# Transformer layer: rotary attention, then gated token-shift feed-forward, 32 sequences

A Trainium2 kernel in raw Bass, and a series of changes to it. Each change is traced through the code, then its result is given.

The kernel pipelines 32 sequences over five queues. Each queue runs `step(b, par)` with its own prologue, a 13-trip loop of two steps, and an epilogue, and one step holds work for several neighbouring sequences. The rotated q and k are split into high and low parts, stored to `parts_scratch`, and loaded back as 48-row stacks in `q_st` and `k_st`, double-buffered by sequence parity, with two further rows for the row maximum. The tensor queue computes `score` tiles for row maxima seven units ahead of the `score_T` tiles that are exponentiated, and it places the dense products in between. Order between queues comes from semaphores, most of whose targets `Seq.count` derives from the sequence number.

## The inputs

The reference program's inputs, by name, type and shape:

~~~text
L0_attn_x: float32 [32, 512, 256]
L0_attn_Wq: float32 [256, 256]
L0_attn_Wk: float32 [256, 256]
L0_attn_Wv: float32 [256, 256]
L0_attn_Wu: float32 [256, 256]
L0_attn_bu: float32 [256]
L0_ffn_W_r: float32 [256, 256]
L0_ffn_W_k: float32 [256, 256]
L0_ffn_W_v: float32 [256, 256]
L0_ffn_mu_r: float32 [256]
L0_ffn_mu_k: float32 [256]
~~~

## The kernel

This version passes the check below. Parts that the changes do not touch are left out, as marked.

~~~python
from contextlib import ExitStack
import concourse.bass as bass
from concourse import mybir
ALU = mybir.AluOpType
ACT = mybir.ActivationFunctionType
AX = mybir.AxisListType
F32 = mybir.dt.float32
F32R = mybir.dt.float32r
BF16 = mybir.dt.bfloat16
P = 128
B, T, C = 32, 512, 256
H, D = 16, 16
HALF = D // 2
CB = C // P
TC = T // P
GH = 4
NG = H // GH
UNITS = NG * TC
SCORES = UNITS * GH
LEAD = 7
COPIES = 3
SROWS = COPIES * D
MROWS = 2
PAIRS = H // 2
VW = D + 1
SLOTS = 2
EPS = 1e-5
FIRST, LAST = -3, B + 1
LOOP_FROM, LOOP_PAIRS = 2, 13
CONSTS = 7
LOOP_TO = LOOP_FROM + 2 * LOOP_PAIRS
class Seq:
    def __init__(self, add, i=None):
        self.add, self.i = add, i
    def plus(self, d):
        return Seq(self.add + d, self.i)
    def active(self):
        return self.i is not None or 0 <= self.add < B
    def index(self, eng):
        return self.add if self.i is None else eng.snap(self.i * 2 + self.add)
    def has(self, per, n):
        return self.i is not None or per * self.add + n > 0
    def count(self, per, n):
        if self.i is None:
            return min(max(per * self.add + n, 0), per * B)
        assert per * self.add + n > 0
        return self.i * (2 * per) + (per * self.add + n)
def layer_kernel(nc, x, wq, wk, wv, wu, bu, w_r, w_k, w_v, mu_r, mu_k, cos_t, sin_t, out):
    scratch = nc.dram_tensor("parts_scratch", [2, 2, 2 * D, H * T], F32)
    with ExitStack() as ctx:
        def sb(name, shape, dt=F32):
            return ctx.enter_context(nc.sbuf_tensor(name, shape, dt))
        def sem(name):
            return ctx.enter_context(nc.semaphore(name))
        ident = sb("ident", [P, P])
        WEIGHTS = ("q", "k", "v", "u", "r", "fk", "fv")
# ... lines 57 to 98 left out
        f_hi = sb("f_hi", [P, CB, T], F32R)
        f_lo = sb("f_lo", [P, CB, T], F32R)
        gate = sb("gate", [P, TC, C])
        st_ps = ctx.enter_context(nc.psum_tensor("st_ps", [P, 2, T], F32))
        s_ps = ctx.enter_context(nc.psum_tensor("s_ps", [P, 2, T], F32))
        pv_ps = ctx.enter_context(nc.psum_tensor("pv_ps", [P, 2, T], F32))
        d_ps = ctx.enter_context(nc.psum_tensor("d_ps", [P, 2, T], F32))
        w_qk_in, w_in, c_in, ident_ok, const_ok = sem("w_qk_in"), sem("w_in"), sem("c_in"), sem("ident_ok"), sem("const_ok")
        wT_ready, w_hi_done, wT_done = sem("wT_ready"), sem("w_hi_done"), sem("wT_done")
        x_in, xres_in, parts_out, stack_in = sem("x_in"), sem("xres_in"), sem("parts_out"), sem("stack_in")
        mrow_in, attn_in, out_stored = sem("mrow_in"), sem("attn_in"), sem("out_stored")
        st_ready, s_ready, pv_done = sem("st_ready"), sem("s_ready"), sem("pv_done")
        xT_ready, qk_ready, v_ready = sem("xT_ready"), sem("qk_ready"), sem("v_ready")
        mt_ready, wu_ready, yT_ready = sem("mt_ready"), sem("wu_ready"), sem("yT_ready")
        k_ready, r_ready, o_ready = sem("k_ready"), sem("r_ready"), sem("o_ready")
        exp_done, xn_done, xnT_done = sem("exp_done"), sem("xn_done"), sem("xnT_done")
        v_done, hi_done = sem("v_done"), sem("hi_done")
        yn_done, ynT_done = sem("yn_done"), sem("ynT_done")
        xnT_split = sem("xnT_split")
# ... lines 118 to 131 left out
        JOBS = [("O", -2, 1, gated, 2, 2), ("V", 1, 0, v_done, 2, 1), ("M", 0, 1, msplit, 8, 4),
# ... lines 133 to 141 left out
        NUMBER = {(name, n): k for k, (name, _, n, *_) in enumerate(JOBS)}
        BANK = {job: k % 2 for job, k in NUMBER.items()}
        DENSE = ["O1", "V0", "V1", "XT", "WU0", "WU1", "Q0", "Q1", "YT", "K0", "K1", "FK0", "FK1", "R0", "R1", "O0"]
        MAX_T = {1: (0, 1), 5: (0, 2), 9: (0, 3), 13: (1, 0)}
# ... lines 146 to 156 left out
        def weight_bank(w):
            return (d_ps, st_ps, s_ps, pv_ps)[w // 2][:, w % 2, :]
        def steps(eng, body, first=FIRST):
            for b in range(first, LOOP_FROM):
                body(Seq(b), b % 2)
            with eng.Fori(0, LOOP_PAIRS) as i:
                for par in range(2):
                    body(Seq(LOOP_FROM + par, i), par)
            for b in range(LOOP_TO, LAST + 1):
                body(Seq(b), b % 2)
        def first(s):
            return s.i is None and s.add == 0
        def head_at(p):
            return PAIRS * (p % 2) + p // 2
        def row_max_at(b, u, j):
            n = GH * (u + LEAD) + j
            return (b, n) if n < SCORES else (b.plus(1), n - SCORES)
        def max_place(n):
            pair, half, qc = n // 8, 1 - n % 2, n % 8 // 2
            return half, pair, qc
        block = ctx.enter_context(nc.Block())
        @block.sync
        def _(sp):
            sp.dma_start(xn[:, :, :], x[0].rearrange("(c p) d -> p c d", p=P)).then_inc(x_in, 16)
            for w, src in enumerate((wq, wk, wv, wu, w_r, w_k, w_v)):
                dst, src = probs[:, w // GH, w % GH, :], src.rearrange("(o p) c -> p o c", p=P)
                if WEIGHTS[w] != "u":
                    sp.dma_start(dst.rearrange("p (o c) -> p o c", o=CB), src).then_inc(w_qk_in if w < 2 else w_in, 16)
                    continue
                for e in range(2):
                    for o in range(CB):
                        sp.dma_start(dst.rearrange("p (o i e c) -> p o i e c", o=CB, i=CB, e=2)[:, :, o, e, :],
                                     src.rearrange("p o (e i c) -> p o e i c", e=2, i=CB)[:, :, e, o, :]).then_inc(w_in, 16)
            sp.dma_start(cos_sb[:, :], cos_t).then_inc(c_in, 16)
            sp.dma_start(sin_sb[:, :], sin_t).then_inc(c_in, 16)
            sp.dma_start(bu_sb[:, :], bu.rearrange("(a c) -> a c", a=1).to_broadcast([P, C])).then_inc(c_in, 16)
            for n, mu in enumerate((mu_r, mu_k)):
                for o in range(CB):
                    sp.dma_start(mu_sb[:, n, o:o + 1],
                                 mu[o * P:(o + 1) * P].rearrange("(p a) -> p a", a=1)).then_inc(c_in, 16)
            def carry_wait(b):
                if b.i is not None:
                    sp.sem_inc(sp_passed, 1)
            def step(b, par):
                def store_out():
                    s = b.plus(-2)
                    if s.active():
                        n = s.index(sp)
                        sp.wait_ge(out_done, s.count(2, 2))
                        carry_wait(b)
                        sp.dma_start(out[n].rearrange("(c p) d -> p c d", p=P),
                                     gate[:, :, :]).then_inc(out_stored, 16)
                def load_stacks(go):
                    s = b.plus(1)
                    if not s.active():
                        return
                    if go == 0:
                        sp.wait_ge(parts_out, s.count(32, 32))
                        carry_wait(b)
                        if b.plus(-1).has(SCORES, SCORES):
                            sp.wait_ge(st_ready, b.plus(-1).count(SCORES, SCORES))
                    n = 1 - par
                    for half in range(2):
                        row, cols = 64 * half, slice(half * PAIRS * T, (half + 1) * PAIRS * T)
                        src_q, src_k = scratch[n, 0][:, cols], scratch[n, 1][:, cols]
                        twice = bass.AP(src_q.tensor, src_q.offset, [[H * T, D], [0, 2], [1, PAIRS * T]])
                        both = bass.AP(src_k.tensor, src_k.offset, [[H * T, D], [D * H * T, 2], [1, PAIRS * T]])
                        if go == 0:
                            pieces = ((q_st[n], row, 2 * D, twice), (k_st[n], row, 2 * D, both))
                        else:
                            pieces = ((q_st[n], row + 2 * D, D, src_q[D:2 * D]), (k_st[n], row + 2 * D, D, src_k[0:D]))
                        for dst, at, count, src in pieces:
                            sp.dma_start(dst[at:at + count, :, :].bitcast(F32).rearrange("p h t -> p (h t)"),
                                         src).then_inc(stack_in, 16)
                def move_attn(s, g):
                    if not s.active():
                        return
                    sp.wait_ge(attn_done, s.count(4, g + 1))
                    carry_wait(b)
                    if g == 0:
                        if s.plus(-1).has(2, 2):
                            sp.wait_ge(wu_ready, s.plus(-1).count(2, 2))
                    for j in range(GH):
                        row = P * (g // 2) + 64 * (j % 2) + D * (2 * (g % 2) + j // 2)
                        sp.dma_start(attnT[row % P:row % P + D, row // P, :],
                                     attn[32 * j:32 * j + D, :]).then_inc(attn_in, 16)
                def move_max(s, g):
                    if not s.active():
                        return
                    sp.wait_ge(msplit, s.count(8, 2 * g + 2))
                    dst = q_st[(s.add) % 2]
                    for half in range(2):
                        for m in range(MROWS):
                            row = 64 * half + SROWS + m
                            sp.dma_start(dst[row:row + 1, 2 * g:2 * g + 2, :].bitcast(F32)
                                         .rearrange("p h (c t) -> p (h c) t", c=TC),
                                         mparts[half * 2 * TC:(half + 1) * 2 * TC, m, :].bitcast(F32)).then_inc(mrow_in, 16)
                def load_residual():
                    if b.active():
                        n = b.index(sp)
                        if b.plus(-2).has(2, 2):
                            sp.wait_ge(out_done, b.plus(-2).count(2, 2))
                        carry_wait(b)
                        sp.dma_start(y[par][:, :, :], x[n].rearrange("(c p) d -> p c d", p=P)).then_inc(xres_in, 16)
                def load_x():
                    s = b.plus(3)
                    if s.active():
                        n = s.index(sp)
                        sp.wait_ge(xT_ready, b.plus(2).count(2, 2))
                        carry_wait(b)
                        sp.dma_start(xn[:, :, :], x[n].rearrange("(c p) d -> p c d", p=P)).then_inc(x_in, 16)
                def store_parts(s, half, t):
                    if s.active():
                        sp.wait_ge(sub2, s.count(2, t + 1))
                        carry_wait(b)
                        if s.plus(-2).has(128, 128):
                            sp.wait_ge(stack_in, s.plus(-2).count(128, 128))
                        sp.dma_start(scratch[half, t].rearrange("(k r i) (h c) -> (i h) (k r) c", k=2, r=2, h=H),
                                     parts[:, t, :, :, :].bitcast(F32).rearrange("p k r c -> p (k r) c")).then_inc(parts_out, 16)
                move_attn(b.plus(-1), 3)
                move_max(b, 1)
                store_out()
                store_parts(b.plus(1), 1 - par, 1)
                load_stacks(0)
                load_x()
                load_residual()
                move_max(b, 2)
                load_stacks(1)
                move_attn(b, 0)
                move_max(b, 3)
                move_attn(b, 1)
                move_max(b.plus(1), 0)
                move_attn(b, 2)
                store_parts(b.plus(2), par, 0)
            steps(sp, step, FIRST + 1)
            sp.wait_ge(out_stored, 16 * B)
        @block.gpsimd
        def _(pool):
            nc.gpsimd.memset(ident[:, :], 0.0).then_inc(ident_ok, 1)
# ... lines 296 to 298 left out
            pool.wait_ge(ident_ok, 2)
            nc.gpsimd.memset(mhalf[:, :], -0.5).then_inc(const_ok, 1)
            pool.wait_ge(const_ok, 1)
            def step(b, par):
                def finish():
                    s = b.plus(-2)
                    if s.active():
                        for n in range(2):
                            pool.wait_ge(gated, s.count(2, n + 1))
                            t = gate[:, 2 * n:2 * n + 2, :]
                            nc.gpsimd.tensor_tensor(t, t, y[par][:, 2 * n:2 * n + 2, :], ALU.add).then_inc(out_done, 1)
                def add_bu():
                    s = b.plus(-1)
                    if s.active():
                        pool.wait_ge(xres_in, s.count(16, 16))
                        nc.gpsimd.tensor_tensor(y[1 - par][:, :, :], y[1 - par][:, :, :],
                                                bu_sb[:, :].rearrange("p (a c) -> p a c", a=1)
                                                .to_broadcast([P, TC, C]), ALU.add).then_inc(bu_added, 1)
                def rope_mults(t, r):
                    s = b.plus(2)
                    if s.active() and not first(s):
                        k = 6 * t + 2 * r
                        pool.wait_ge(qk_done, s.count(4, 2 * t + r + 1))
                        if r == 0:
                            if s.plus(-1).has(32, 32):
                                pool.wait_ge(parts_out, s.plus(-1).count(32, 32))
                            nc.gpsimd.tensor_tensor(rot[:, t, 1, :], rope_t[:, 0, :], sin_sb[:, :],
                                                    ALU.mult).then_inc(rope_step, 1)
# ... lines 327 to 335 left out
                def rope_sums(t):
                    s = b.plus(2)
                    if s.active() and not first(s):
                        pool.wait_ge(rope_step, s.count(12, 6 * t + 3))
                        nc.gpsimd.tensor_tensor(rot[:, t, 1, :], rot[:, t, 1, :], rope_t[:, 0, :],
                                                ALU.add).then_inc(rope_step, 1)
                        pool.wait_ge(rope_step, s.count(12, 6 * t + 4))
                        nc.gpsimd.tensor_tensor(rot[:, t, 0, :], rot[:, t, 0, :], rope_t[:, 1, :],
                                                ALU.subtract).then_inc(rope_step, 1)
                def low_parts(t):
                    s = b.plus(2)
                    if s.active() and not first(s):
                        pool.wait_ge(hi_done, s.count(2, t + 1))
                        nc.gpsimd.tensor_tensor(parts[:, t, 1, :, :], rot[:, t, :, :], parts[:, t, 0, :, :],
                                                ALU.subtract).then_inc(sub2, 1)
                def difference(o):
                    s = b.plus(-1)
                    if s.active():
                        pool.wait_ge(ynT_done, s.count(2, o + 1))
                        if s.plus(-1).has(2, o + 1):
                            pool.wait_ge(r_lo_done, s.plus(-1).count(2, o + 1))
                        nc.gpsimd.tensor_tensor(xrT[:, o, :], ynT[:, o, 1:T + 1], ynT[:, o, 0:T],
                                                ALU.subtract).then_inc(diff_done, 1)
                def low_r(o):
                    s = b.plus(-1)
                    if s.active():
                        pool.wait_ge(r_hi_done, s.count(2, o + 1))
                        nc.gpsimd.tensor_tensor(r_lo[:, o, :], xrT[:, o, :], r_hi[:, o, :],
                                                ALU.subtract).then_inc(r_lo_done, 1)
                def low_a(o):
                    s = b.plus(-1)
                    if s.active():
                        pool.wait_ge(a_hi_done, s.count(2, o + 1))
                        nc.gpsimd.tensor_tensor(f_lo[:, o, :], attnT[:, o, :], f_hi[:, o, :],
                                                ALU.subtract).then_inc(a_lo_done, 1)
                def low_f(k, o):
                    s = b.plus(-1)
                    if s.active():
                        pool.wait_ge(f_hi_done, s.count(4, 2 * k + o + 1))
                        nc.gpsimd.tensor_tensor(f_lo[:, o, :], mixT[:, o, :], f_hi[:, o, :],
                                                ALU.subtract).then_inc(f_lo_done, 1)
                def scales(s, n, stat, scale, ve, mean, rs, nm):
                    if s.active():
                        a, z = 2 * n, 2 * n + 2
                        pool.wait_ge(stat, s.count(6, 3 * n + 3))
                        nc.gpsimd.tensor_tensor(rs[:, a:z], ve[:, a:z], mhalf[:, :], ALU.pow).then_inc(scale, 1)
                        pool.wait_ge(scale, s.count(4, 2 * n + 1))
                        nc.gpsimd.tensor_tensor(nm[:, a:z], mean[:, a:z], rs[:, a:z], ALU.mult).then_inc(scale, 1)
                def square(o):
                    s = b.plus(-1)
                    if s.active():
                        pool.wait_ge(relu_done, s.count(2, o + 1))
                        nc.gpsimd.tensor_tensor(mixT[:, o, :], mixT[:, o, :], mixT[:, o, :], ALU.mult).then_inc(ksq_done, 1)
# ... lines 389 to 415 left out
            for n in range(2):
                pool.wait_ge(const_ok, 3 * n + 1)
                nc.gpsimd.memset(v_ext[n][:, :, :], 1.0).then_inc(const_ok, 1)
                for half in range(2):
                    pool.wait_ge(const_ok, 3 * n + 2 + half)
                    nc.gpsimd.memset(k_st[n][64 * half + 32:64 * half + 64, :, :].bitcast(F32), 1.0).then_inc(const_ok, 1)
            pool.wait_ge(const_ok, 7)
            nc.gpsimd.memset(ynT[:, :, 0:1], 0.0).then_inc(const_ok, 1)
            pool.wait_ge(const_ok, 8)
            pool.wait_ge(c_in, 16 * CONSTS)
            steps(pool, step, FIRST + 1)
        @block.scalar
        def _(act):
            def step(b, par):
                def v_evac(n):
                    s = b.plus(1)
                    if s.active():
                        act.wait_ge(v_ready, s.count(2, n + 1))
                        if b.plus(-1).has(UNITS, UNITS):
                            act.wait_ge(pv_done, b.plus(-1).count(UNITS, UNITS))
                        nc.scalar.activation(
                            v_ext[1 - par][:, 2 * n:2 * n + 2, 0:H * VW].rearrange("p c (h d) -> p c h d", h=H)[:, :, :, 0:D],
                            d_ps[:, BANK["V", n], :].rearrange("p (c h d) -> p c h d", c=2, h=H), ACT.Copy).then_inc(v_done, 1)
                def xT_evac(n):
                    s = b.plus(2)
                    if s.active():
                        act.wait_ge(xT_ready, s.count(2, n + 1))
                        if s.plus(-1).has(2, 2):
                            act.wait_ge(v_ready, s.plus(-1).count(2, 2))
                        nc.scalar.activation(xnT_hi[:, n, :], d_ps[:, BANK["XT", n], :], ACT.Copy).then_inc(xnT_done, 1)
                def yT_evac(n):
                    s = b.plus(-1)
                    if s.active():
                        act.wait_ge(yT_ready, s.count(2, n + 1))
                        if s.plus(-1).has(4, 4):
                            act.wait_ge(shift_done, s.plus(-1).count(4, 4))
                        if b.has(NG, 1):
                            act.wait_ge(attn_done, b.count(NG, 1))
                        nc.scalar.activation(ynT[:, n, 1:T + 1], d_ps[:, BANK["YT", n], :], ACT.Copy).then_inc(ynT_done, 1)
                def norm1(c):
                    s = b.plus(2)
                    if s.active():
                        act.wait_ge(ln1_scale, s.count(4, 2 * (c // 2) + 2))
                        nc.scalar.activation(xn[:, c, :], xn[:, c, :], ACT.Identity, scale=rs1[:, c:c + 1],
                                             bias=nm1[:, c:c + 1]).then_inc(xn_done, 1)
                def norm2(n):
                    s = b.plus(-1)
                    if s.active():
                        act.wait_ge(ln2_scale, s.count(4, 2 * n + 2))
                        if s.plus(-1).has(4, 4):
                            act.wait_ge(f_lo_done, s.plus(-1).count(4, 4))
                        for c in (2 * n, 2 * n + 1):
                            nc.scalar.activation(yn[:, c, :], y[1 - par][:, c, :], ACT.Identity, scale=rs2[:, c:c + 1],
                                                 bias=nm2[:, c:c + 1]).then_inc(yn_done, 1)
                def qk_evac(t, r):
                    s = b.plus(2)
                    if s.active():
                        act.wait_ge(qk_ready, s.count(4, 2 * t + r + 1))
                        if s.has(12, 6 * t):
                            act.wait_ge(rope_step, s.count(12, 6 * t))
                        nc.scalar.activation(rope_t[:, r, :], d_ps[:, BANK["QK"[t], r], :],
                                             ACT.Copy).then_inc(qk_done, 1)
                def high(t):
                    s = b.plus(2)
                    if s.active():
                        act.wait_ge(rope_step, s.count(12, 6 * t + 6))
                        nc.scalar.activation(parts[:, t, 0, :, :], rot[:, t, :, :], ACT.Copy).then_inc(hi_done, 1)
                def relu(n):
                    s = b.plus(-1)
                    if s.active():
                        act.wait_ge(k_ready, s.count(2, n + 1))
                        act.wait_ge(f_lo_done, s.count(4, n + 1))
                        nc.scalar.activation(mixT[:, n, :], d_ps[:, BANK["FK", n], :], ACT.Relu).then_inc(relu_done, 1)
                def high_r(o):
                    s = b.plus(-1)
                    if s.active():
                        act.wait_ge(shift_done, s.count(4, 3 + o))
                        if s.plus(-1).has(2, 2):
                            act.wait_ge(r_ready, s.plus(-1).count(2, 2))
                        nc.scalar.activation(r_hi[:, o, :], xrT[:, o, :], ACT.Copy).then_inc(r_hi_done, 1)
                def high_a(o):
                    s = b.plus(-1)
                    if s.active():
                        act.wait_ge(attn_in, s.count(64 * NG, 64 * 2 * (o + 1)))
                        if s.plus(-1).has(2, 2):
                            act.wait_ge(o_ready, s.plus(-1).count(2, 2))
                        nc.scalar.activation(f_hi[:, o, :], attnT[:, o, :], ACT.Copy).then_inc(a_hi_done, 1)
                def high_f(k, o):
                    s = b.plus(-1)
                    if not s.active():
                        return
                    if k == 0:
                        act.wait_ge(shift_done, s.count(4, 1 + o))
                        act.wait_ge(wu_ready, s.count(2, 2))
                    else:
                        act.wait_ge(ksq_done, s.count(2, o + 1))
                        act.wait_ge(k_ready, s.count(2, 2))
                    nc.scalar.activation(f_hi[:, o, :], mixT[:, o, :], ACT.Copy).then_inc(f_hi_done, 1)
                def tanh(n):
                    s = b.plus(-1)
                    if s.active():
                        act.wait_ge(r_ready, s.count(2, n + 1))
                        if s.has(16, 0):
                            act.wait_ge(out_stored, s.count(16, 0))
                        nc.scalar.activation(gate[:, 2 * n:2 * n + 2, :].rearrange("p c d -> p (c d)"),
                                             d_ps[:, BANK["R", n], :], ACT.Tanh, scale=0.5).then_inc(tanh_done, 1)
# ... lines 522 to 524 left out
                          (3, 1): [(high_a, 1)], (3, 2): [(xT_evac, 0)], (3, 3): [(xT_evac, 1)],
                          (6, 0): [(norm2, 0)], (6, 3): [(qk_evac, 0, 0)],
                          (7, 2): [(norm2, 1)], (7, 3): [(qk_evac, 0, 1)], (8, 2): [(yT_evac, 0)],
                          (8, 3): [(yT_evac, 1)], (9, 3): [(qk_evac, 1, 0)], (10, 0): [(high_f, 0, 0)],
                          (10, 1): [(high_f, 0, 1)], (11, 1): [(high, 0)], (10, 3): [(qk_evac, 1, 1)],
                          (11, 0): [(high_r, 0)], (11, 3): [(relu, 0)], (12, 0): [(high_r, 1)],
                          (12, 3): [(relu, 1)], (13, 1): [(high_f, 1, 0)], (13, 3): [(tanh, 0)],
                          (14, 0): [(high_f, 1, 1)], (14, 3): [(tanh, 1)],
                          (15, 2): [(high, 1)]}
                for u in range(UNITS):
                    for j in range(GH):
                        if b.active():
                            n = GH * u + j
                            act.wait_ge(st_ready, b.count(SCORES, n + 1))
                            if j == 0:
                                if b.has(UNITS, u - SLOTS + 1):
                                    act.wait_ge(pv_done, b.count(UNITS, u - SLOTS + 1))
                            nc.scalar.activation(probs[:, u % SLOTS, j, :], st_ps[:, n % 2, :], ACT.Exp,
                                                 scale=float(D) ** -0.5).then_inc(exp_done, 1)
# ... lines 544 to 547 left out
        def _(dve):
            def turned_weight(w, name):
# ... lines 550 to 552 left out
                def places(tile):
                    for o in range(CB):
                        for i in range(CB):
                            if name in ("q", "k"):
                                yield (src[:, o, i, :].rearrange("p (h i r) -> p r i h", i=HALF, r=2),
                                       tile[:, i, :].rearrange("p (r i h) -> p r i h", r=2, h=H)[:, :, :, o * 8:o * 8 + 8])
                            else:
                                yield src[:, o, i, :], tile[:, i, o * P:(o + 1) * P]
                for block, dst in places(w_hi[name]):
                    nc.vector.tensor_scalar(dst, block, scale, None, ALU.mult).then_inc(w_hi_done, 1)
                dve.wait_ge(w_hi_done, 4 * w + 4)
                for (block, dst), (_, high) in zip(places(w_lo[name]), places(w_hi[name])):
# ... lines 565 to 567 left out
                ins.then_inc(wT_done, 1)
            def step(b, par):
                def row_max(u, qc):
                    s, n = row_max_at(b, u, qc)
                    if s.active():
                        half, pair, chunk = max_place(n)
                        col = GH * TC * (pair // 2) + 2 * TC * half + TC * (pair % 2) + chunk
                        dve.wait_ge(s_ready, s.count(SCORES, n + 1))
                        nc.vector.tensor_reduce(mx[:, col:col + 1], s_ps[:, n % 2, :], AX.X, ALU.max).then_inc(max_done, 1)
                def split_max(s, g, half):
# ... lines 578 to 580 left out
                    if half == 0:
                        dve.wait_ge(mt_ready, s.count(4, g + 1))
                        if s.has(64 * NG, 64 * g):
                            dve.wait_ge(mrow_in, s.count(64 * NG, 64 * g))
                        nc.vector.tensor_scalar(mparts[:, 0, :], m, -1.0, None, ALU.mult).then_inc(msplit, 1)
                    else:
                        dve.wait_ge(msplit, s.count(8, 2 * g + 1))
# ... lines 588 to 639 left out
                def stats1_of(n, stage):
                    s = b.plus(3)
                    if s.active():
                        if stage == 0:
                            dve.wait_ge(x_in, s.count(16, 16))
                        layer_stats(s, n, stage, ln1_stat, xn, stats1, mv1, ve1, mean1, xn_done)
                def stats2_of(n, stage):
                    s = b.plus(-1)
                    if s.active():
                        if stage == 0:
                            dve.wait_ge(res_done, s.count(2, n + 1))
                        layer_stats(s, n, stage, ln2_stat, y[1 - par], stats2, mv2, ve2, mean2, yn_done)
                def split_xnT(n):
                    s = b.plus(2)
                    if s.active():
                        dve.wait_ge(xnT_done, s.count(2, n + 1))
                        nc.vector.tensor_tensor(xnT_lo[:, n, :], d_ps[:, BANK["XT", n], :], xnT_hi[:, n, :],
                                                ALU.subtract).then_inc(xnT_split, 1)
# ... lines 658 to 668 left out
                def gate_v(s, n):
                    if s.active():
                        dve.wait_ge(o_ready, s.count(2, n + 1))
                        dve.wait_ge(tanh_done, s.count(2, n + 1))
                        t = gate[:, 2 * n:2 * n + 2, :].rearrange("p c d -> p (c d)")
                        nc.vector.scalar_tensor_tensor(out=t, in0=t, scalar=1.0, in1=d_ps[:, BANK["O", n], :],
                                                       op0=ALU.add, op1=ALU.mult).then_inc(gated, 1)
                def first_rope(t):
# ... lines 677 to 686 left out
                    nc.vector.tensor_tensor(rope_t[:, 1, :], rope_t[:, 1, :], sin_sb[:, :], ALU.mult).then_inc(rope_step, 1)
                    nc.vector.tensor_tensor(rot[:, t, 1, :], rot[:, t, 1, :], rope_t[:, 0, :], ALU.add).then_inc(rope_step, 1)
                    dve.wait_ge(rope_step, k + 4)
                    nc.vector.tensor_tensor(rot[:, t, 0, :], rot[:, t, 0, :], rope_t[:, 1, :],
                                            ALU.subtract).then_inc(rope_step, 1)
                def first_low(t):
                    if not first(b.plus(2)):
                        return
                    dve.wait_ge(hi_done, t + 1)
                    nc.vector.tensor_tensor(parts[:, t, 1, :, :], rot[:, t, :, :], parts[:, t, 0, :, :],
                                            ALU.subtract).then_inc(sub2, 1)
# ... lines 698 to 732 left out
            for w in range(4, 7):
                turned_weight(w, WEIGHTS[w])
            steps(dve, step, FIRST + 2)
        @block.tensor
        def _(pe):
            pe.wait_ge(ident_ok, 2)
            pe.wait_ge(w_qk_in, 16 * 2)
            for w in range(7):
                if w == 2:
                    pe.wait_ge(w_in, 16 * 8)
                src = probs[:, w // GH, w % GH, :].rearrange("p (o c) -> p o c", o=CB)
                for o in range(CB):
                    for i in range(CB):
                        ins = nc.tensor.transpose(weight_bank(w)[:, (o * CB + i) * P:(o * CB + i + 1) * P],
                                                  src[:, o, i * P:(i + 1) * P], ident[:, :])
                ins.then_inc(wT_ready, 1)
            pe.wait_ge(wT_done, 2)
            def step(b, par):
                def score_T(u, j):
                    if not b.active():
                        return
                    g, c = divmod(u, TC)
                    n, p = GH * u + j, GH * g + j
                    row, slot = 64 * (p % 2), p // 2
                    if c == 0 and j == 0:
                        pe.wait_ge(mrow_in, b.count(64 * NG, 64 * (g + 1)))
                    if b.has(SCORES, n - 1):
                        pe.wait_ge(exp_done, b.count(SCORES, n - 1))
                    nc.tensor.matmul(st_ps[:, n % 2, :],
                                     k_st[par][row:row + SROWS + MROWS, slot, c * P:(c + 1) * P],
                                     q_st[par][row:row + SROWS + MROWS, slot, :], start=True, stop=True).then_inc(st_ready, 1)
                def score(u, j):
                    s, n = row_max_at(b, u, j)
                    if not s.active():
                        return
                    half, slot, qc = max_place(n)
                    row, at = 64 * half, s.add % 2
                    if n == 0:
                        pe.wait_ge(stack_in, s.count(128, 128))
                        if first(s):
                            pe.wait_ge(wT_done, 7)
                    if s.has(SCORES, n - 1):
                        pe.wait_ge(max_done, s.count(SCORES, n - 1))
                    nc.tensor.matmul(s_ps[:, n % 2, :], q_st[at][row:row + SROWS, slot, qc * P:(qc + 1) * P],
                                     k_st[at][row:row + SROWS, slot, :], start=True, stop=True).then_inc(s_ready, 1)
                def values(s, half, u):
                    if not s.active():
                        return
                    g, c = divmod(u, TC)
                    pe.wait_ge(exp_done, s.count(SCORES, GH * (u + 1)))
                    if u == 0:
                        pe.wait_ge(v_done, s.count(2, 2))
                    if c == 0 and s.has(3 * NG, 3 * g - 5):
                        pe.wait_ge(norm_step, s.count(3 * NG, 3 * g - 5))
                    for j in range(GH):
                        h = head_at(GH * g + j)
                        ins = nc.tensor.matmul(pv_ps[32 * j:32 * j + 32, g % 2, :], v_ext[half][:, c, VW * h:VW * h + 32],
                                               probs[:, u % SLOTS, j, :], start=(c == 0), stop=(c == TC - 1))
                    ins.then_inc(pv_done, 1)
                def open_bank(name, n):
                    free = bank_reader(b, NUMBER[name, n])
                    if free is not None:
                        pe.wait_ge(free[0], free[1])
                    return d_ps[:, BANK[name, n], :]
                def row_max_T(s, g):
                    if not s.active():
                        return
                    pe.wait_ge(max_done, s.count(SCORES, GH * TC * (g + 1)))
                    w = GH * TC
                    bank = open_bank("M", g)
                    nc.tensor.transpose(bank[0:w, 0:P], mx[:, g * w:(g + 1) * w], ident[:, :]).then_inc(mt_ready, 1)
                def turn(s, name, n, src, src_done, done):
                    if not s.active():
                        return
                    bank = open_bank(name, n)
                    pe.wait_ge(src_done, s.count(4, 4))
                    for c in range(TC):
                        ins = nc.tensor.transpose(bank[:, c * P:(c + 1) * P], src[:, c, n * P:(n + 1) * P], ident[:, :])
                    ins.then_inc(done, 1)
                def products(bank, w, x, first, last):
                    for k, (a, z) in enumerate(((0, 0), (0, 1), (1, 0))):
                        ins = nc.tensor.matmul(bank, w[a], x[z], start=first and k == 0, stop=last and k == 2)
                    return ins
                def channel_rows(s, name, n, i, w, src, src_done, per, k, done):
                    if not s.active():
                        return
                    bank = open_bank(name, n) if i == 0 else d_ps[:, BANK[name, n], :]
                    if i == 0:
                        pe.wait_ge(src_done, s.count(per, k))
                    ins = products(bank, [t[:, i, n * P:(n + 1) * P] for t in w], [t[:, i, :] for t in src],
                                   i == 0, i == CB - 1)
                    if i == CB - 1:
                        ins.then_inc(done, 1)
                def token_rows(s, name, n, m, w, src, src_done, per, k, done):
                    if not s.active():
                        return
                    bank = open_bank(name, n) if m == 0 else d_ps[:, BANK[name, n], :]
                    if m == 0:
                        pe.wait_ge(src_done, s.count(per, k))
                    c = 2 * n + m
                    for i in range(CB):
# ... lines 834 to 838 left out
                def weight(name):
                    return w_hi[name], w_lo[name]
                def dense(u, half):
                    name = DENSE[u]
                    prev = b.plus(-1)
                    if name == "XT":
                        turn(b.plus(2), "XT", half, xn, xn_done, xT_ready)
                    elif name == "YT":
                        turn(prev, "YT", half, yn, yn_done, yT_ready)
                    elif name[:-1] in ("Q", "K"):
                        channel_rows(b.plus(2), name[0], int(name[1]), half,
                                     weight(name[0].lower()), (xnT_hi, xnT_lo), xnT_split, 2, 2, qk_ready)
                    elif name[:-1] == "FK":
                        channel_rows(prev, "FK", int(name[-1]), half, weight("fk"), (f_hi, f_lo), f_lo_done, 4, 2, k_ready)
                    elif name[:-1] == "V":
                        token_rows(b.plus(1), "V", int(name[-1]), half, weight("v"), (xnT_hi, xnT_lo),
                                   xnT_split, 2, 2, v_ready)
                    elif name[:-1] == "WU":
                        token_rows(prev, "WU", int(name[-1]), half, weight("u"), (f_hi, f_lo), a_lo_done, 2, 2, wu_ready)
                    elif name[:-1] == "R":
                        token_rows(prev, "R", int(name[-1]), half, weight("r"), (r_hi, r_lo), r_lo_done, 2, 2, r_ready)
                    elif name[:-1] == "O":
                        token_rows(b.plus(-2) if name == "O1" else prev, "O", int(name[-1]), half, weight("fv"), (f_hi, f_lo), f_lo_done, 4, 4, o_ready)
                for u in range(UNITS):
                    for j in range(GH):
                        score_T(u, j)
                        score(u, j)
                        if j in (1, 2):
                            dense(u, j - 1)
                    if u == 0:
                        values(b.plus(-1), 1 - par, UNITS - 1)
                    else:
                        values(b, par, u - 1)
                    if u in MAX_T:
                        d, g = MAX_T[u]
                        row_max_T(b.plus(d), g)
            for b in range(FIRST, -1):
                step(Seq(b), b % 2)
            pe.wait_ge(wT_done, 4)
            pe.wait_ge(const_ok, 8)
            steps(pe, step, -1)
_INS = ["L0_attn_x", "L0_attn_Wq", "L0_attn_Wk", "L0_attn_Wv", "L0_attn_Wu", "L0_attn_bu",
        "L0_ffn_W_r", "L0_ffn_W_k", "L0_ffn_W_v", "L0_ffn_mu_r", "L0_ffn_mu_k"]
def kernel(**inputs):
# ... lines 883 to 892 left out
    for name, a in [(n, inputs[n]) for n in _INS] + list(tables.items()):
        a = np.ascontiguousarray(a)
        arrays[f"in_{name}_dram"] = a
        args.append(nc.dram_tensor(f"in_{name}_dram", a.shape, mybir.dt.from_np(a.dtype), kind="ExternalInput").ap())
    args.append(nc.dram_tensor("out_0_dram", (B, T, C), F32, kind="ExternalOutput").ap())
# ... lines 898 to 901 left out
~~~

## The check

Each version is built for the chip and then run in the instruction-level simulator with its race detector on. The run must end, and the outputs must be finite and agree with the reference within bounds. A version can fail by a data race (a PSUM bank conflict among them), a semaphore race, a deadlock, NaN or inf, wrong values, a read of memory that it has not written, or a refusal by the build. The simulator fills memory that was never written with NaN and refuses most reads of bytes that still belong to an earlier tile.

## Change 1, to the kernel above

~~~diff
--- before.py
+++ after.py
@@ -105,7 +105,7 @@
         d_ps = ctx.enter_context(nc.psum_tensor("d_ps", [P, 2, T], F32))
         w_qk_in, w_in, c_in, ident_ok, const_ok = sem("w_qk_in"), sem("w_in"), sem("c_in"), sem("ident_ok"), sem("const_ok")
         wT_ready, w_hi_done, wT_done = sem("wT_ready"), sem("w_hi_done"), sem("wT_done")
-        x_in, xres_in, parts_out, stack_in = sem("x_in"), sem("xres_in"), sem("parts_out"), sem("stack_in")
+        x_in, xres_in, parts_out, stack_in, stack2_in = sem("x_in"), sem("xres_in"), sem("parts_out"), sem("stack_in"), sem("stack2_in")
         mrow_in, attn_in, out_stored = sem("mrow_in"), sem("attn_in"), sem("out_stored")
         st_ready, s_ready, pv_done = sem("st_ready"), sem("s_ready"), sem("pv_done")
         xT_ready, qk_ready, v_ready = sem("xT_ready"), sem("qk_ready"), sem("v_ready")
@@ -172,7 +172,7 @@
             n = GH * (u + LEAD) + j
             return (b, n) if n < SCORES else (b.plus(1), n - SCORES)
         def max_place(n):
-            pair, half, qc = n // 8, 1 - n % 2, n % 8 // 2
+            pair, half, qc = n // 8, n % 2, n % 8 // 2
             return half, pair, qc
         block = ctx.enter_context(nc.Block())
         @block.sync
~~~

The change declares a new semaphore `stack2_in` and makes `max_place` take even score numbers from half 0 and odd ones from half 1. Two things are to be checked: whether `score`, `row_max` and the `mx` columns that `split_max` and `move_max` use still agree on each score's half, and whether every semaphore wait keeps its meaning with `stack2_in` allocated but neither raised nor awaited.

`score` takes `half, slot, qc` from `max_place(n)` and reads from row `64 * half`; `row_max` calls `max_place(n)` for the same `n` to form `col`. For n from 16g to 16g+15, `n // 8` gives two pairs, `n % 2` both halves and `n % 8 // 2` four chunks. The 16 columns 16g + 8*half + 4*(pair % 2) + chunk are therefore each written once. `row_max_T` waits for `GH * TC * (g + 1)` maxima before it transposes exactly those columns. `move_max` sends eight partitions from `half * 2 * TC` to row `64 * half + SROWS + m`, slots 2g and 2g+1. Only the order inside a group has moved, and each column carries its own half.

At `n == 0` the tensor queue waits for `stack_in` at `s.count(128, 128)`, which is eight transfers of 16 and covers both halves, so either may be read first. The bank `n % 2` and the `max_done` wait at n - 1 depend on `n` alone. `stack2_in` comes from its own `sem(...)` call and the diff names it on no other line, so every existing count keeps its raisers and its targets.

Verdict: it passes the check.

Result: the version passed the check.

## Change 2, to the kernel above

~~~diff
--- before.py
+++ after.py
@@ -210,23 +210,23 @@
                     s = b.plus(1)
                     if not s.active():
                         return
+                    if b.i is None and b.add <= 0:
+                        sp.wait_ge(const_ok, 7)
                     if go == 0:
                         sp.wait_ge(parts_out, s.count(32, 32))
                         carry_wait(b)
                         if b.plus(-1).has(SCORES, SCORES):
                             sp.wait_ge(st_ready, b.plus(-1).count(SCORES, SCORES))
-                    n = 1 - par
+                    n, slots = 1 - par, slice(go * PAIRS // 2, (go + 1) * PAIRS // 2)
                     for half in range(2):
-                        row, cols = 64 * half, slice(half * PAIRS * T, (half + 1) * PAIRS * T)
-                        src_q, src_k = scratch[n, 0][:, cols], scratch[n, 1][:, cols]
-                        twice = bass.AP(src_q.tensor, src_q.offset, [[H * T, D], [0, 2], [1, PAIRS * T]])
-                        both = bass.AP(src_k.tensor, src_k.offset, [[H * T, D], [D * H * T, 2], [1, PAIRS * T]])
-                        if go == 0:
-                            pieces = ((q_st[n], row, 2 * D, twice), (k_st[n], row, 2 * D, both))
-                        else:
-                            pieces = ((q_st[n], row + 2 * D, D, src_q[D:2 * D]), (k_st[n], row + 2 * D, D, src_k[0:D]))
-                        for dst, at, count, src in pieces:
-                            sp.dma_start(dst[at:at + count, :, :].bitcast(F32).rearrange("p h t -> p (h t)"),
+                        row, at = 64 * half, (2 * half + go) * PAIRS // 2 * T
+                        src_q, src_k = [scratch[n, t][:, at:at + PAIRS // 2 * T] for t in range(2)]
+                        twice = bass.AP(src_q.tensor, src_q.offset, [[H * T, D], [0, 2], [1, PAIRS // 2 * T]])
+                        both = bass.AP(src_k.tensor, src_k.offset, [[H * T, D], [D * H * T, 2], [1, PAIRS // 2 * T]])
+                        for dst, at, count, src in ((q_st[n], row, 2 * D, twice), (k_st[n], row, 2 * D, both),
+                                                    (q_st[n], row + 2 * D, D, src_q[D:2 * D]),
+                                                    (k_st[n], row + 2 * D, D, src_k[0:D])):
+                            sp.dma_start(dst[at:at + count, slots, :].bitcast(F32).rearrange("p h t -> p (h t)"),
                                          src).then_inc(stack_in, 16)
                 def move_attn(s, g):
                     if not s.active():
@@ -270,7 +270,7 @@
                         sp.wait_ge(sub2, s.count(2, t + 1))
                         carry_wait(b)
                         if s.plus(-2).has(128, 128):
-                            sp.wait_ge(stack_in, s.plus(-2).count(128, 128))
+                            sp.wait_ge(stack_in, s.plus(-2).count(256, 256))
                         sp.dma_start(scratch[half, t].rearrange("(k r i) (h c) -> (i h) (k r) c", k=2, r=2, h=H),
                                      parts[:, t, :, :, :].bitcast(F32).rearrange("p k r c -> p (k r) c")).then_inc(parts_out, 16)
                 move_attn(b.plus(-1), 3)
@@ -278,11 +278,11 @@
                 store_out()
                 store_parts(b.plus(1), 1 - par, 1)
                 load_stacks(0)
-                load_x()
-                load_residual()
                 move_max(b, 2)
                 load_stacks(1)
+                load_x()
                 move_attn(b, 0)
+                load_residual()
                 move_max(b, 3)
                 move_attn(b, 1)
                 move_max(b.plus(1), 0)
@@ -768,9 +768,11 @@
                     half, slot, qc = max_place(n)
                     row, at = 64 * half, s.add % 2
                     if n == 0:
-                        pe.wait_ge(stack_in, s.count(128, 128))
+                        pe.wait_ge(stack_in, s.count(256, 128))
                         if first(s):
                             pe.wait_ge(wT_done, 7)
+                    if n == SCORES // 2:
+                        pe.wait_ge(stack_in, s.count(256, 256))
                     if s.has(SCORES, n - 1):
                         pe.wait_ge(max_done, s.count(SCORES, n - 1))
                     nc.tensor.matmul(s_ps[:, n % 2, :], q_st[at][row:row + SROWS, slot, qc * P:(qc + 1) * P],
@@ -863,8 +865,9 @@
                     for j in range(GH):
                         score_T(u, j)
                         score(u, j)
-                        if j in (1, 2):
-                            dense(u, j - 1)
+                        if j == 1:
+                            dense(u, 0)
+                            dense(u, 1)
                     if u == 0:
                         values(b.plus(-1), 1 - par, UNITS - 1)
                     else:
~~~

The change loads the stacks by slot halves, lets `score` start after the first, adds a `const_ok` wait, moves `load_x` and `load_residual` later, and issues both `dense` halves together. Two things are to be checked: whether `stack_in` at `s.count(256, 128)` proves that all `go == 0` transfers have landed, and whether `s.count(256, 256)` covers every stack read of `scratch` before `store_parts` overwrites it.

Each `load_stacks(go)` issues four pieces for each of two halves: eight transfers, each adding 16 to `stack_in`. For the first sequence, at b = -1, `move_max(b, 2)` returns at once, so the second eight follow the first with only the `const_ok` wait between them. All sixteen are then in flight on one semaphore. Their outer dimensions are 32 or 16 rows against 16, so each runs on all 16 engines.

The Trainium skill's page "DMA: Bandwidth & Descriptors" says each engine posts its own +1 when its share has landed, and that engines finish independently. Eight engines that have completed all sixteen shares give 8 x 16 = 128, while the other eight have landed nothing. The `n == 0` wait in `score`, `s.count(256, 128)` = 128, then passes, and the matmul reads rows of `q_st` and `k_st` that `go == 0` has not filled. Increments of the second set can help to meet the count, so it does not prove that the first set has landed.

For `store_parts`, sixteen transfers of 16 make 256 per sequence, so its number names every stack read. It is first awaited for the third sequence, after `score` has already met the ambiguous 128.

Verdict: it fails with a semaphore race.

Result: the version failed with a semaphore race.

~~~text
SemaphoreRace: PE (I-6516) waits for semaphore $111 stack_in >= 128, which can be met by SP (I-78) (incremented it to 16), SP (I-79) (incremented it to 32), SP (I-80) (incremented it to 48), SP (I-81) (incremented it to 64), SP (I-82) (incremented it to 80), SP (I-83) (incremented it to 96), SP (I-84) (incremented it to 112), SP (I-85) (incremented it to 128) and also by SP (I-84) (incremented it to 112), SP (I-85) (incremented it to 128), SP (I-87) (incremented it to 144), SP (I-88) (incremented it to 160), SP (I-89) (incremented it to 176), SP (I-90) (incremented it to 192), SP (I-91) (incremented it to 208), SP (I-92) (incremented it to 224): on hardware the wait may pass after either.
~~~

## Change 3, to the kernel above

This one passes the check and is taken as given; later changes start from it.

~~~diff
--- before.py
+++ after.py
@@ -172,7 +172,7 @@
             n = GH * (u + LEAD) + j
             return (b, n) if n < SCORES else (b.plus(1), n - SCORES)
         def max_place(n):
-            pair, half, qc = n // 8, 1 - n % 2, n % 8 // 2
+            pair, half, qc = n // 8, n % 2, n % 8 // 2
             return half, pair, qc
         block = ctx.enter_context(nc.Block())
         @block.sync
@@ -210,6 +210,8 @@
                     s = b.plus(1)
                     if not s.active():
                         return
+                    if b.i is None and b.add <= 0:
+                        sp.wait_ge(const_ok, 7)
                     if go == 0:
                         sp.wait_ge(parts_out, s.count(32, 32))
                         carry_wait(b)
@@ -278,11 +280,11 @@
                 store_out()
                 store_parts(b.plus(1), 1 - par, 1)
                 load_stacks(0)
-                load_x()
-                load_residual()
                 move_max(b, 2)
                 load_stacks(1)
+                load_x()
                 move_attn(b, 0)
+                load_residual()
                 move_max(b, 3)
                 move_attn(b, 1)
                 move_max(b.plus(1), 0)
@@ -863,8 +865,9 @@
                     for j in range(GH):
                         score_T(u, j)
                         score(u, j)
-                        if j in (1, 2):
-                            dense(u, j - 1)
+                        if j == 1:
+                            dense(u, 0)
+                            dense(u, 1)
                     if u == 0:
                         values(b.plus(-1), 1 - par, UNITS - 1)
                     else:
~~~

## Change 4, on top of change 3

~~~diff
--- before.py
+++ after.py
@@ -172,8 +172,19 @@
             n = GH * (u + LEAD) + j
             return (b, n) if n < SCORES else (b.plus(1), n - SCORES)
         def max_place(n):
-            pair, half, qc = n // 8, n % 2, n % 8 // 2
+            pair, half, qc = n // 8, 1 - n % 2, n % 8 // 2
             return half, pair, qc
+        def stack_pieces(n, half, go):
+            row, cols = 64 * half, slice(half * PAIRS * T, (half + 1) * PAIRS * T)
+            src_q, src_k = scratch[n, 0][:, cols], scratch[n, 1][:, cols]
+            twice = bass.AP(src_q.tensor, src_q.offset, [[H * T, D], [0, 2], [1, PAIRS * T]])
+            both = bass.AP(src_k.tensor, src_k.offset, [[H * T, D], [D * H * T, 2], [1, PAIRS * T]])
+            if go == 0:
+                pieces = ((q_st[n], row, 2 * D, twice), (k_st[n], row, 2 * D, both))
+            else:
+                pieces = ((q_st[n], row + 2 * D, D, src_q[D:2 * D]), (k_st[n], row + 2 * D, D, src_k[0:D]))
+            return [(dst[at:at + count, :, :].bitcast(F32).rearrange("p h t -> p (h t)"), src)
+                    for dst, at, count, src in pieces]
         block = ctx.enter_context(nc.Block())
         @block.sync
         def _(sp):
@@ -429,6 +440,16 @@
         @block.scalar
         def _(act):
             def step(b, par):
+                def load_half(go, k):
+                    s = b.plus(1)
+                    if not s.active() or (b.i is None and b.add == FIRST):
+                        return
+                    if b.i is None and b.add <= 0:
+                        act.wait_ge(const_ok, 7)
+                    if go == 0 and k == 0:
+                        act.wait_ge(parts_out, s.count(32, 32))
+                    dst, src = stack_pieces(1 - par, 1, go)[k]
+                    act.dma_start(dst, src).then_inc(stack_in, 16)
                 def v_evac(n):
                     s = b.plus(1)
                     if s.active():
@@ -533,6 +554,8 @@
                           (12, 3): [(relu, 1)], (13, 1): [(high_f, 1, 0)], (13, 3): [(tanh, 0)],
                           (14, 0): [(high_f, 1, 1)], (14, 3): [(tanh, 1)],
                           (15, 2): [(high, 1)]}
+                extras[4, 2], extras[5, 0] = [(load_half, 0, 0)], [(load_half, 0, 1)]
+                extras[5, 2], extras[6, 1] = [(load_half, 1, 0)], [(load_half, 1, 1)]
                 for u in range(UNITS):
                     for j in range(GH):
                         if b.active():
~~~

The change restores the earlier half order in `max_place`, adds a helper `stack_pieces`, and has the scalar queue issue half 1's stack transfers through `load_half`. Two things are to be checked: whether the increments of `stack_in` from `load_stacks` and `load_half` together total the 128 per sequence that its waits count, and whether each half 1 row of `q_st` and `k_st` has a single, ordered writer.

`load_stacks` still runs `for half in range(2)` with two pieces per half and per `go`: eight transfers of 16, 128 per sequence. `load_half` adds `stack_pieces(1 - par, 1, go)[k]` for two values of `go` and two of `k`: four transfers of 16, 64 more. `stack_in` climbs by 192 per sequence, while `score` and `store_parts` count 128.

At b = -1, `par` is 1, so both queues fill buffer 0 for the first sequence. The sync queue's third transfer of `go == 0` writes 32 rows of `q_st[0]` from row 64. `load_half(0, 0)`, at `extras[4, 2]`, writes the same rows 64-95 from the same `twice`. Each queue waits for `const_ok` at 7 and `parts_out` at 32, and neither waits for the other's transfer.

The Trainium skill's page "DMA: Bandwidth & Descriptors" leaves only a waited completion semaphore to order two DMAs, so these writes race. Both carry the same values, but the surplus raises also let `score` pass 128 with transfers outstanding. The writers clash at the transfers themselves, ahead of the wait that counts them.

Verdict: it fails with a data race.

Result: the version failed with a data race.

~~~text
RaceCondition: Single-core race (core 0)
WRITE(q_st0) without proper synchronization with prior op WRITE(q_st0) that updates stack_in to 32, but this WRITE only waited on stack_in >= 0. Both are SDMA packets (numbered per (queue, engine) ring, over the whole run, in the order their producers registered them): prior is packets on HWDGE queue of Activation (qActDynamicHW) engines 0,1,2,3,4,5,6,7,8,9,10,11,12,13,14,15 (#0 on engine 0); current is packets on HWDGE queue of SP (qSPDynamicHW) engines 0,1,2,3,4,5,6,7,8,9,10,11,12,13,14,15 (#23 on engine 0): different DMA queues, and nothing but a waited semaphore orders packets across queue [cut]
[cut]
~~~
